# A change to a kernel

A Trainium2 kernel in Tile for eight cores. Each change is traced through the code before it is run; then its result is given, and at the end why.

## The inputs

From the reference program:

~~~python
kernel_name = 'mk_perceiver_d1_seqx_r4_c18f9a'
~~~

The reference program's inputs, by name, type and shape, before any split over the cores:

~~~text
x: bfloat16 [32, 64, 256]
ctx_1024: bfloat16 [32, 1601, 256]
L0_xattn_W_Q: bfloat16 [256, 256]
L0_xattn_b_Q: bfloat16 [256]
L0_xattn_W_K: bfloat16 [256, 256]
L0_xattn_b_K: bfloat16 [256]
L0_xattn_W_V: bfloat16 [256, 256]
L0_xattn_b_V: bfloat16 [256]
L0_xattn_W_O: bfloat16 [256, 256]
L0_xattn_b_O: bfloat16 [256]
L0_attn_Win: bfloat16 [256, 1024]
L0_attn_bin: bfloat16 [1024]
L0_attn_Wx: bfloat16 [512, 48]
L0_attn_bx: bfloat16 [48]
L0_attn_Wdt: bfloat16 [16, 512]
L0_attn_bdt: bfloat16 [512]
L0_attn_A_log: bfloat16 [512, 16]
L0_attn_Dp: bfloat16 [512]
L0_attn_Wout: bfloat16 [512, 256]
L0_attn_bout: bfloat16 [256]
L0_ffn_router_w: bfloat16 [8, 256]
L0_ffn_router_b: bfloat16 [8]
L0_ffn_w1: bfloat16 [8, 1024, 256]
L0_ffn_b1: bfloat16 [8, 1024]
L0_ffn_w2: bfloat16 [8, 256, 1024]
L0_ffn_b2: bfloat16 [8, 256]
~~~

## The kernel

This version passes the check below.

~~~python
from contextlib import nullcontext
import numpy as np
import concourse.bass as bass
from concourse import mybir
F = mybir.ActivationFunctionType
A = mybir.AluOpType
DT = mybir.dt
AX = mybir.AxisListType
ET = mybir.EngineType
ALL = ("core_a", "core_b", "hbm")
S = 1601
NT = 13
NP = 7
EPS = 1e-5
YS = 1.25
HI = (0, 1, 2, 3, 4, 5, 11, 12)
OFF = 600
D_LO, D_HI = 1e-25, 1e30
bf, f32 = DT.bfloat16, DT.float32
def input_shard_spec():
    return {"x": (ALL, None, None), "ctx_1024": (ALL, None, None)}
class Kern:
    NB = {"sc": 2, "pv": 1, "pj": 3}
    def __init__(self, tc, ins, outs):
        self.tc, self.nc, self.ins, self.outs = tc, tc.nc, ins, outs
    def ptile(self, shape, dtype, tag):
        return self.ps.tile(shape, dtype, tag=tag, name=tag, bufs=self.NB[tag])
    def static(self, shape, dtype, name, zero=False):
        t = self.wp.tile(shape, dtype, name=name)
        if zero:
            self.nc.gpsimd.memset(t[:], 0.0)
        return t
    def w2d(self, name, key, k, n, eng):
        t = self.wp.tile([128, k, n], bf, name=name)
        eng.dma_start(out=t[:], in_=self.ins[key][:, :].rearrange("(k p) n -> p k n", p=128))
        return t
    def setup_early(self):
        nc, ins = self.nc, self.ins
        nc.scalar.preload_act_table_set("natural_log_exp_and_others")
        self.slow = False
        self.dst = self.static([128, 2, 4], f32, "dst")
        xt = self.xt = self.static([128, 2, 256], bf, "xt")
        nc.sync.dma_start(out=xt[:], in_=ins["x"][:, :, :].rearrange("(t b) l d -> (b l) t d", t=2))
        self.ctxT = {}
        self.lastT = self.static([128, 2, 4], bf, "lastT")
        br = self.static([6, 128], bf, "br")
        self.load_ctx(0, pieces=((0, 512),))
        for i, nm in enumerate(["Q", "K", "V"]):
            nc.sync.dma_start(out=br[2 * i:2 * i + 2, :], in_=ins["L0_xattn_b_" + nm][:].rearrange("(k p) -> k p", p=128))
        nc.sync.dma_start_transpose(out=self.ctxT[0][:, :, 512:1600], in_=ins["ctx_1024"][0, 512:1600, :])
        consts = np.zeros((128, 148), np.float32)
        p = np.arange(128)
        consts[p, p] = 1.0
        consts[p, 128 + (p % 64) // 16] = 0.25
        consts[p, 132 + p // 64] = 1.0
        cd = nc.inline_tensor(consts, name="consts")
        cs = self.static([128, 148], f32, "cs")
        nc.gpsimd.dma_start(cs[:], cd[:, :])
        lastr = self.static([4, 256], bf, "lastr")
        nc.gpsimd.dma_start(out=lastr[:], in_=ins["ctx_1024"][:, 1600, :])
        self.wk = self.w2d("wk", "L0_xattn_W_K", 2, 256, nc.scalar)
        self.wq = self.w2d("wq", "L0_xattn_W_Q", 2, 256, nc.scalar)
        self.wv = self.w2d("wv", "L0_xattn_W_V", 2, 256, nc.scalar)
        self.warm = self.static([128, 512], bf, "warm")
        nc.vector.memset(self.warm[:], 0.0)
        wps = self.ptile([128, 512], f32, "pj")
        for i in range(9):
            nc.tensor.matmul(wps[:], lhsT=self.warm[:, 0:128], rhs=self.warm[:], start=True, stop=True)
        self.eps = self.static([128, 1], f32, "eps")
        nc.gpsimd.memset(self.eps[:], EPS)
        self.ones = self.static([128, 128], bf, "ones")
        nc.gpsimd.memset(self.ones[:], 1.0)
        self.ident = self.static([128, 128], bf, "ident")
        nc.vector.tensor_copy(self.ident[:], cs[:, 0:128])
        self.mqb = self.static([128, 4], bf, "mqb")
        nc.vector.tensor_copy(self.mqb[:], cs[:, 128:132])
        self.m2 = cs[:, 132:134]
        self.sel = self.static([128, 64], bf, "sel")
        nc.vector.tensor_tensor(self.sel[:], cs[:, 0:64], cs[:, 64:128], op=A.add)
        self.Vs = [self.static([128, NT, 8, 34], bf, f"V{i}") for i in range(2)]
        for v in self.Vs:
            nc.gpsimd.memset(v[:, :, :, 32:34], 1.0)
        self.x1 = self.static([128, 2, 256], f32, "x1")
        nc.gpsimd.tensor_copy(self.x1[:], xt[:])
        self.xns = [self.static([128, 256], bf, f"xns{i}", zero=True) for i in range(4)]
        xnT = self.static([128, 2, 256], bf, "xnT")
        for t in range(2):
            self.ln_pre(xt[:, t, :], 128, 0, self.xns[t])
        for t in range(2):
            self.ln_post(128, 0, self.xns[t], xnT[:, :, 128 * t:128 * t + 128])
        pq = self.ptile([128, 2, 256], f32, "pj")
        for k in range(2):
            for kk in range(2):
                nc.tensor.matmul(pq[:, k, :], lhsT=self.wq[:, kk, 128 * k:128 * k + 128], rhs=xnT[:, kk, :], start=(kk == 0), stop=(kk == 1))
        pt = self.ptile([128, 16], bf, "pj")
        nc.tensor.transpose(pt[:, 0:6], br[:], self.ident[0:6, 0:6])
        for k in range(2):
            nc.tensor.transpose(pt[:, 8 + 4 * k:12 + 4 * k], lastr[:, 128 * k:128 * k + 128], self.ident[0:4, 0:4])
        self.bqkv = self.static([128, 6], f32, "bqkv")
        nc.vector.tensor_copy(self.bqkv[:], pt[:, 0:6])
        nc.vector.tensor_copy(self.lastT[:].rearrange("p k b -> p (k b)"), pt[:, 8:16])
        self.fix_ctx(0)
        qT = self.qT = self.static([128, 2, 256], bf, "qT")
        self.qbd = self.static([128, 2, 4, 4, 64], bf, "qbd")
        nc.vector.tensor_tensor(qT[:], pq[:], self.bqkv[:, 0:2].unsqueeze(2).to_broadcast([128, 2, 256]), op=A.add)
        self.mk_qbd(0)
    def mk_qbd(self, b):
        for k in range(2):
            self.nc.vector.tensor_tensor(self.qbd[:, k, b], self.qT[:, k, 64 * b:64 * b + 64].unsqueeze(1).to_broadcast([128, 4, 64]), self.mqb[:].unsqueeze(2).to_broadcast([128, 4, 64]), op=A.mult)
    def load_ctx(self, b, pieces=((0, 1600),)):
        t = self.cxp.tile([128, 2, 1616], bf, tag="ctxT", name="ctxT")
        for a, z in pieces:
            self.nc.sync.dma_start_transpose(out=t[:, :, a:z], in_=self.ins["ctx_1024"][b, a:z, :])
        self.ctxT[b] = t
    def fix_ctx(self, b):
        self.nc.gpsimd.tensor_copy(self.ctxT[b][:, :, 1600:1601], self.lastT[:, :, b:b + 1])
    def setup_mid(self):
        nc, ins = self.nc, self.ins
        self.load_ctx(1)
        self.fix_ctx(1)
        self.wo = self.w2d("wo", "L0_xattn_W_O", 2, 256, nc.gpsimd)
        self.win = self.w2d("win", "L0_attn_Win", 2, 1024, nc.gpsimd)
        wxr = self.w2d("wxr", "L0_attn_Wx", 4, 48, nc.gpsimd)
        alog = self.w2d("alog", "L0_attn_A_log", 4, 16, nc.gpsimd)
        br = self.br = self.static([128, 128], bf, "br2", zero=True)
        self.bo = {}
        row = 0
        for nm, n in [("L0_attn_bin", 8), ("L0_attn_bdt", 4), ("L0_attn_Dp", 4)]:
            nc.gpsimd.dma_start(out=br[row:row + n, :], in_=ins[nm][:].rearrange("(k p) -> k p", p=128))
            self.bo[nm] = row
            row += n
        nc.gpsimd.dma_start(out=br[row:row + 64, :], in_=ins["L0_ffn_b1"][:, :].rearrange("e (k p) -> (e k) p", p=128))
        self.bo["b1"] = row
        row += 64
        nc.gpsimd.dma_start(out=br[row:row + 1, 0:16], in_=ins["L0_attn_bx"][0:16].unsqueeze(0))
        nc.gpsimd.dma_start(out=br[row:row + 1, 32:64], in_=ins["L0_attn_bx"][16:48].unsqueeze(0))
        self.bo["bx"] = row
        self.wdt = self.static([128, 512], bf, "wdt", zero=True)
        nc.gpsimd.dma_start(out=self.wdt[0:16, :], in_=ins["L0_attn_Wdt"][:, :])
        self.wx = self.static([128, 4, 128], bf, "wx", zero=True)
        nc.gpsimd.tensor_copy(self.wx[:, :, 0:16], wxr[:, :, 0:16])
        nc.gpsimd.tensor_copy(self.wx[:, :, 32:64], wxr[:, :, 16:48])
        self.bcrow = self.static([128, 3, 256], f32, "bcrow")
        nc.gpsimd.dma_start(out=self.bcrow[:, 0, :], in_=ins["L0_xattn_b_O"][:].unsqueeze(0).to_broadcast([128, 256]))
        nc.gpsimd.dma_start(out=self.bcrow[:, 1, :], in_=ins["L0_attn_bout"][:].unsqueeze(0).to_broadcast([128, 256]))
        nc.gpsimd.dma_start(out=self.bcrow[:, 2, 0:8], in_=ins["L0_ffn_router_b"][:].unsqueeze(0).to_broadcast([128, 8]))
        self.wout = self.w2d("wout", "L0_attn_Wout", 4, 256, nc.gpsimd)
        rw = self.static([8, 256], bf, "rw")
        nc.gpsimd.dma_start(out=rw[:], in_=ins["L0_ffn_router_w"][:, :])
        self.b2 = self.static([128, 256], bf, "b2", zero=True)
        nc.gpsimd.dma_start(out=self.b2[0:8, :], in_=ins["L0_ffn_b2"][:, :])
        self.oTs = [self.static([128, 2, 128], bf, f"oT{i}", zero=True) for i in range(2)]
        self.yTs = [self.static([128, 4, 128], bf, f"yT{i}", zero=True) for i in range(2)]
        self.lg = self.static([128, 16], f32, "lg")
        nc.gpsimd.memset(self.lg[:, 8:16], -3e38)
        self.m8 = self.static([128, 16], f32, "m8")
        nc.gpsimd.memset(self.m8[:, 0:8], -3e38)
        self.mr = self.static([128, 16], f32, "mr")
        self.g = self.static([128, 4], f32, "g")
        self.cf = self.static([128, 8], f32, "cf")
        self.cT = self.static([128, 256], bf, "cT")
        self.cbc = self.static([128, 8, 256], bf, "cbc")
        self.yb = self.static([128, 2, 256], bf, "yb", zero=True)
        self.cb = self.static([128, 128], bf, "cb", zero=True)
        self.dA = []
        for i in range(4):
            t = self.static([128, 16, 64], bf, f"dA{i}")
            nc.gpsimd.memset(t[:, :, 0:1], 0.0)
            self.dA.append(t)
        yield
        pt = self.ptile([128, 128], bf, "pj")
        nc.tensor.transpose(pt[:], br[:], self.ident[:])
        self.bias = self.static([128, 128], f32, "bias")
        nc.vector.tensor_copy(self.bias[:], pt[:])
        pr = self.ptile([128, 2, 8], bf, "pj")
        for k in range(2):
            nc.tensor.transpose(pr[:, k, :], rw[:, 128 * k:128 * k + 128], self.ident[0:8, 0:8])
        self.rwT = self.static([128, 2, 8], bf, "rwT")
        nc.vector.tensor_copy(self.rwT[:], pr[:])
        bvr = self.static([128, 2, 128], bf, "bvr")
        nc.vector.tensor_copy(bvr[:], self.bqkv[:, 4:6].unsqueeze(2).to_broadcast([128, 2, 128]))
        pb = self.ptile([128, 256], f32, "pj")
        for k in range(2):
            nc.tensor.matmul(pb[:], lhsT=bvr[:, k, :], rhs=self.wo[:, k, :], start=(k == 0), stop=(k == 1))
        nc.vector.tensor_tensor(self.bcrow[:, 0, :], pb[:], self.bcrow[:, 0, :], op=A.add)
        nc.vector.tensor_tensor(self.x1[:], self.x1[:], self.bcrow[:, 0, :].unsqueeze(1).to_broadcast([128, 2, 256]), op=A.add)
        aneg = self.static([128, 4, 16], f32, "aneg")
        nc.scalar.activation(aneg[:], alog[:], F.Exp)
        self.arep = self.static([128, 4, 16, 64], bf, "arep")
        for d in range(4):
            nc.gpsimd.tensor_scalar(self.arep[:, d], aneg[:, d].unsqueeze(2).to_broadcast([128, 16, 64]), -1.0, 0.0, op0=A.mult, op1=A.add)
        self.ddp = self.static([128, 4, 128], bf, "ddp")
        o = self.bo["L0_attn_Dp"]
        for d in range(4):
            nc.gpsimd.tensor_scalar(self.ddp[:, d, :], self.ident[:], self.bias[:, o + d:o + d + 1], 0.0, op0=A.mult, op1=A.add)
        self.xn3T = self.static([128, 2, 256], bf, "xn3T", zero=True)
        self.x2 = self.static([128, 2, 256], f32, "x2")
        self.res = self.static([128, 2, 260], bf, "res", zero=True)
        yield
    def load_moe(self, es):
        for e in es:
            t = self.static([128, 2, 1024], bf, f"w1_{e}")
            self.nc.sync.dma_start_transpose(out=t[:], in_=self.ins["L0_ffn_w1"][e])
            self.w1.append(t)
            t = self.static([128, 8, 256], bf, f"w2_{e}")
            self.nc.sync.dma_start_transpose(out=t[:], in_=self.ins["L0_ffn_w2"][e])
            self.w2.append(t)
    def ln_pre(self, src, n, r0, xn, newton=False):
        nc, w = self.nc, self.wk_
        st = w.tile([128, 6], f32, tag="lnst", name="lnst", bufs=2)
        mv = w.tile([128, 2], f32, tag="lnmv", name="lnmv", bufs=2)
        R = slice(r0, r0 + n)
        nc.vector.bn_stats(st[R], src)
        nc.vector.bn_aggr(mv[R], st[R])
        if newton:
            v = mv[R, 1:2]
            nc.vector.tensor_scalar(v, v, EPS, None, op0=A.add)
            yt = w.tile([128, 1], f32, tag="nwy", name="nwy")
            tt = w.tile([128, 1], f32, tag="nwt", name="nwt")
            y, q = yt[R], tt[R]
            nc.vector.tensor_scalar(q.bitcast(DT.int32), v.bitcast(DT.int32), 1, None, op0=A.arith_shift_right)
            nc.vector.tensor_scalar(y.bitcast(DT.int32), q.bitcast(DT.int32), -1.0, float(0x5F3759DF), op0=A.mult, op1=A.add)
            for _ in range(2):
                nc.vector.scalar_tensor_tensor(q, y, v, y, op0=A.mult, op1=A.mult)
                nc.vector.tensor_scalar(q, q, -0.5, 1.5, op0=A.mult, op1=A.add)
                nc.vector.tensor_tensor(y, y, q, op=A.mult)
            nc.vector.tensor_copy(v, y)
        else:
            nc.scalar.activation(mv[R, 1:2], mv[R, 1:2], F.Ln, bias=self.eps[R])
            nc.scalar.activation(mv[R, 1:2], mv[R, 1:2], F.Exp, scale=-0.5)
        nc.vector.tensor_scalar(xn[R], src, mv[R, 0:1], mv[R, 1:2], op0=A.subtract, op1=A.mult)
    def ln_post(self, n, r0, xn, dst):
        nc = self.nc
        pt = self.ptile([128, 2, n], f32, "pj")
        for k in range(2):
            nc.tensor.matmul(pt[:, k, :], lhsT=xn[:, 128 * k:128 * k + 128], rhs=self.ident[:, r0:r0 + n], start=True, stop=True)
        nc.vector.tensor_copy(dst, pt[:])
    def proj(self, b, p):
        nc = self.nc
        if p == 0:
            self.kT[b] = self.kvp.tile([128, 2, 1616], bf, tag="kT", name="kT")
            self.V[b] = self.Vs[b % 2]
        kT, V, ctxT = self.kT[b], self.V[b], self.ctxT[b]
        s0 = 256 * p
        n = min(256, S - s0)
        pk = self.ptile([128, 2, 256], f32, "pj")
        for k in range(2):
            for kk in range(2):
                nc.tensor.matmul(pk[:, k, 0:n], lhsT=self.wk[:, kk, 128 * k:128 * k + 128], rhs=ctxT[:, kk, s0:s0 + n], start=(kk == 0), stop=(kk == 1))
        nc.vector.tensor_tensor(kT[:, :, s0:s0 + n], pk[:, :, 0:n], self.bqkv[:, 2:4].unsqueeze(2).to_broadcast([128, 2, n]), op=A.add)
        pv_ = self.ptile([128, 2, 256], f32, "pj")
        m = 2 if n == 256 else 1
        for jj in range(m):
            ns = min(128, n - 128 * jj)
            for kk in range(2):
                nc.tensor.matmul(pv_[0:ns, jj, :], lhsT=ctxT[:, kk, s0 + 128 * jj:s0 + 128 * jj + ns], rhs=self.wv[:, kk, :], start=(kk == 0), stop=(kk == 1))
        nc.scalar.copy(V[0:ns, 2 * p:2 * p + m, :, 0:32], pv_[0:ns, 0:m, :].rearrange("p m (g d) -> p m g d", g=8))
    def scores(self, b, j):
        nc, kT = self.nc, self.kT[b]
        ns = min(128, S - 128 * j)
        sc = self.ptile([128, 2, 2, 256], f32, "sc")
        for k in range(2):
            for rg in range(2):
                r = slice(64 * rg, 64 * rg + 64)
                nc.tensor.matmul(sc[0:ns, rg, k, :], lhsT=kT[r, k, 128 * j:128 * j + ns], rhs=self.qbd[r, k, b, :, :].rearrange("p a b -> p (a b)"), start=True, stop=True, skip_group_check=True)
        pt = self.ptp.tile([128, 2, 2, 256], bf, tag="PT", name="PT")
        nc.scalar.activation(pt[0:ns], sc[0:ns], F.Exp)
        self.PT[b, j] = pt
    def pvmm(self, b, j):
        nc = self.nc
        ns = min(128, S - 128 * j)
        if j == 0:
            self.pv[b] = self.ptile([128, 8, 33], f32, "pv")
        pt = self.PT.pop((b, j))
        for g in range(8):
            k, i = g // 4, g % 4
            self.pvacc(b, j, g, pt[0:ns, i // 2, k, 128 * (i % 2):128 * (i % 2) + 128])
    def pvacc(self, b, j, g, pt):
        ns = min(128, S - 128 * j)
        self.nc.tensor.matmul(self.pv[b][:, g, :], lhsT=pt, rhs=self.V[b][0:ns, j, g, 0:33], start=(j == 0 and g == 0), stop=(j == NT - 1), skip_group_check=True)
    def norm(self, b):
        nc, w, pv = self.nc, self.wk_, self.pv[b]
        den = pv[:, :, 32]
        rd = w.tile([128, 8, 1], f32, tag="rd", name="rd")
        rdm = w.tile([128, 8, 2], f32, tag="rdm", name="rdm")
        om = w.tile([128, 8, 2, 16], bf, tag="om", name="om")
        nc.vector.reciprocal(rd[:, :, 0], den)
        nc.vector.tensor_tensor(rdm[:], rd[:].to_broadcast([128, 8, 2]), self.m2.unsqueeze(1).to_broadcast([128, 8, 2]), op=A.mult)
        nc.vector.tensor_tensor(om[:], pv[:, :, 0:32].rearrange("p g (h d) -> p g h d", h=2), rdm[:].unsqueeze(3).to_broadcast([128, 8, 2, 16]), op=A.mult)
        if not self.slow:
            nc.vector.tensor_reduce(self.dst[:, 0, b:b + 1], den, axis=AX.X, op=A.max)
            nc.vector.tensor_reduce(self.dst[:, 1, b:b + 1], den, axis=AX.X, op=A.min)
        po = self.ptile([128, 2, 64], f32, "pj")
        for k in range(2):
            nc.tensor.matmul(po[:, k, :], lhsT=om[:, 4 * k:4 * k + 4].rearrange("p g h d -> p (g h d)"), rhs=self.sel[:], start=True, stop=True)
        c0 = 64 * (b % 2)
        nc.vector.tensor_copy(self.oTs[b % 2][:, :, c0:c0 + 64], po[:])
    def check_range(self):
        nc, w = self.nc, self.wk_
        mm = w.tile([128, 2], f32, tag="mm", name="mm")
        bad = w.tile([128, 2], bf, tag="bad", name="bad")
        nc.vector.tensor_reduce(mm[:, 0:1], self.dst[:, 0], axis=AX.X, op=A.max)
        nc.vector.tensor_reduce(mm[:, 1:2], self.dst[:, 1], axis=AX.X, op=A.min)
        nc.vector.tensor_scalar(bad[:, 0:1], mm[:, 0:1], D_HI, None, op0=A.is_le)
        nc.vector.tensor_scalar(bad[:, 1:2], mm[:, 1:2], D_LO, None, op0=A.is_ge)
        pf = self.ptile([128, 2], f32, "pj")
        nc.tensor.matmul(pf[:], lhsT=self.ones[:], rhs=bad[:], start=True, stop=True)
        cnt = w.tile([128, 1], f32, tag="cnt", name="cnt")
        nc.vector.tensor_copy(mm[:], pf[:])
        nc.vector.tensor_tensor(cnt[:], mm[:, 0:1], mm[:, 1:2], op=A.add)
        nc.vector.tensor_scalar(self.res[:, 1, 256:257], cnt[:], -1.0, 256.0, op0=A.mult, op1=A.add)
    def recompute(self):
        nc, w = self.nc, self.wk_
        self.slow = True
        nc.vector.tensor_tensor(self.x1[:], self.xt[:], self.bcrow[:, 0, :].unsqueeze(1).to_broadcast([128, 2, 256]), op=A.add)
        for b in range(4):
            ctxT = self.ctxT[b] = self.cxp.tile([128, 2, 1616], bf, tag="ctxT", name="ctxT")
            for j in range(NT):
                ns = min(128, S - 128 * j)
                raw = self.ptp.tile([128, 2, 2, 256], bf, tag="PT", name="raw")
                rw = raw[0:ns, 0, 0, :]
                nc.sync.dma_start(out=rw, in_=self.ins["ctx_1024"][b, 128 * j:128 * j + ns, :])
                pt = self.ptile([128, 2, 128], f32, "pj")
                for k in range(2):
                    nc.tensor.matmul(pt[:, k, 0:ns], lhsT=raw[0:ns, 0, 0, 128 * k:128 * k + 128], rhs=self.ident[0:ns, 0:ns], start=True, stop=True, skip_group_check=True)
                nc.vector.tensor_copy(ctxT[:, :, 128 * j:128 * j + ns], pt[:, :, 0:ns])
            for p in range(NP):
                self.proj(b, p)
            kT = self.kT[b]
            self.pv[b] = self.ptile([128, 8, 33], f32, "pv")
            for k in range(2):
                for i in range(4):
                    r = slice(64 * (i // 2), 64 * (i // 2) + 64)
                    lq = self.qbd[r, k, b, 2 * (i % 2):2 * (i % 2) + 2, :].rearrange("p a b -> p (a b)")
                    sc = []
                    mx = w.tile([128, 4], f32, tag="mx", name="mx")
                    for c in range(2):
                        t = self.ptile([128, 2, 512], f32, "sc")
                        sc.append(t)
                        for h in range(2):
                            s0 = 1024 * c + 512 * h
                            n = min(512, S - s0)
                            nc.tensor.matmul(t[:, h, 0:n], lhsT=lq, rhs=kT[r, k, s0:s0 + n], start=True, stop=True)
                            nc.vector.tensor_reduce(mx[:, 2 * c + h:2 * c + h + 1], t[:, h, 0:n], axis=AX.X, op=A.max)
                    nm = w.tile([128, 1], f32, tag="nm", name="nm")
                    nc.vector.tensor_reduce(nm[:], mx[:], axis=AX.X, op=A.max)
                    nc.vector.tensor_scalar(nm[:], nm[:], -1.0, None, op0=A.mult)
                    P = w.tile([128, 32, 64], bf, tag="bc", name="P", bufs=2)
                    P = P[:].rearrange("p a b -> p (a b)")
                    for c in range(2):
                        for h in range(2):
                            s0 = 1024 * c + 512 * h
                            n = min(512, S - s0)
                            nc.scalar.activation(P[:, s0:s0 + n], sc[c][:, h, 0:n], F.Exp, bias=nm[:])
                    for j in range(NT):
                        ns = min(128, S - 128 * j)
                        pp = self.ptile([128, 128], f32, "pj")
                        nc.tensor.matmul(pp[0:ns, :], lhsT=P[:, 128 * j:128 * j + ns], rhs=self.ident[:], start=True, stop=True)
                        ptt = self.ptp.tile([128, 2, 2, 256], bf, tag="PT", name="PTs")
                        pt = ptt[0:ns, 0, 0, 0:128]
                        nc.vector.tensor_copy(pt, pp[0:ns, :])
                        self.pvacc(b, j, 4 * k + i, pt)
            for _ in self.ssm(b):
                pass
        for c0, n in ((0, 128), (128, 64), (192, 64)):
            for _ in self.moe(c0, n):
                pass
    def ssm(self, b):
        nc, w = self.nc, self.wk_
        r0, t = 64 * (b % 2), b // 2
        R = slice(r0, r0 + 64)
        last = b == 3
        self.norm(b)
        if last and not self.slow:
            self.check_range()
        yield 2.5
        oT = self.oTs[b % 2]
        po = self.ptile([128, 256], f32, "pj")
        for k in range(2):
            nc.tensor.matmul(po[:], lhsT=oT[:, k, :], rhs=self.wo[:, k, :], start=(k == 0), stop=(k == 1))
        nc.vector.tensor_tensor(self.x1[R, t, :], po[R], self.x1[R, t, :], op=A.add)
        xns = self.xns[b % 2]
        self.ln_pre(self.x1[R, t, :], 64, r0, xns)
        nc.gpsimd.tensor_tensor(self.x1[R, t, :], self.x1[R, t, :], self.bcrow[R, 1, :], op=A.add)
        yield 4
        xnT = w.tile([128, 2, 64], bf, tag="xn2T", name="xn2T")
        self.ln_post(64, r0, xns, xnT[:])
        yield 1
        pz = self.ptile([128, 8, 64], f32, "pj")
        for j in range(8):
            for kk in range(2):
                nc.tensor.matmul(pz[:, j, :], lhsT=self.win[:, kk, 128 * j:128 * j + 128], rhs=xnT[:, kk, :], start=(kk == 0), stop=(kk == 1))
        o = self.bo["L0_attn_bin"]
        z = w.tile([128, 8, 64], f32, tag="z", name="z")
        nc.vector.tensor_tensor(z[:], pz[:], self.bias[:, o:o + 8].unsqueeze(2).to_broadcast([128, 8, 64]), op=A.add)
        e = w.tile([128, 8, 64], f32, tag="ez", name="ez")
        xs = w.tile([128, 8, 64], bf, tag="xs", name="xs", bufs=2)
        for h in range(2):
            q = slice(4 * h, 4 * h + 4)
            nc.vector.tensor_scalar(e[:, q], z[:, q], -40.0, None, op0=A.max)
            nc.scalar.activation(e[:, q], e[:, q], F.Exp, scale=-1.0)
            nc.scalar.activation(e[:, q], e[:, q], F.Ln, bias=1.0)
            nc.scalar.activation(e[:, q], e[:, q], F.Exp, scale=-1.0)
            nc.vector.tensor_tensor(xs[:, q], z[:, q], e[:, q], op=A.mult)
        yield 4.5
        pp = self.ptile([128, 64], f32, "pj")
        for d in range(4):
            nc.tensor.matmul(pp[:], lhsT=self.wx[:, d, :], rhs=xs[:, d, :], start=(d == 0), stop=(d == 3))
        xp = w.tile([128, 64], bf, tag="xp", name="xp", bufs=2)
        o = self.bo["bx"]
        nc.vector.tensor_scalar(xp[:], pp[:], self.bias[:, o:o + 1], None, op0=A.add)
        scr = self.dram.tile([32, 64], bf, tag="scr", name="scr")
        nc.sync.dma_start(out=scr[:], in_=xp[32:64, :])
        bc = w.tile([128, 32, 64], bf, tag="bc", name="bc", bufs=2)
        nc.sync.dma_start(out=bc[:], in_=scr[:].rearrange("n t -> (n t)").unsqueeze(0).to_broadcast([128, 2048]).rearrange("p (n t) -> p n t", n=32))
        yield 1
        while b > 0 and b - 1 not in self.fronts:
            yield 0.5
        pd = self.ptile([128, 4, 64], f32, "pj")
        for d in range(4):
            nc.tensor.matmul(pd[:, d, :], lhsT=self.wdt[:, 128 * d:128 * d + 128], rhs=xp[:], start=True, stop=True)
        dx = w.tile([128, 4, 64], f32, tag="dx", name="dx")
        o = self.bo["L0_attn_bdt"]
        nc.vector.tensor_tensor(dx[:], pd[:], self.bias[:, o:o + 4].unsqueeze(2).to_broadcast([128, 4, 64]), op=A.add)
        ea = w.tile([128, 4, 64], f32, tag="ea", name="ea")
        nc.scalar.activation(ea[:], dx[:], F.Abs)
        nc.scalar.activation(ea[:], ea[:], F.Exp, scale=-1.0)
        nc.scalar.activation(ea[:], ea[:], F.Ln, bias=1.0)
        dl = w.tile([128, 4, 64], bf, tag="dl", name="dl", bufs=2)
        nc.vector.scalar_tensor_tensor(dl[:], dx[:], 0.0, ea[:], op0=A.max, op1=A.add)
        u = w.tile([128, 4, 64], bf, tag="u", name="u", bufs=2)
        nc.vector.tensor_tensor(u[:], dl[:], xs[:, 0:4, :], op=A.mult)
        fl = lambda ap: ap.rearrange("p n t -> p (n t)")
        yT = self.yTs[b % 2]
        H = {}
        yield 0
        def front(d):
            dbx = w.tile([128, 16, 64], bf, tag="dbx", name="dbx", bufs=2)
            h = H[d] = w.tile([128, 16, 64], bf, tag="h", name="h", bufs=3)
            dA = self.dA[d][:, :, 1:64]
            nc.vector.tensor_tensor(dA, dl[:, d, 1:64].unsqueeze(1).to_broadcast([128, 16, 63]), self.arep[:, d, :, 1:64], op=A.mult)
            self.lastexp = nc.scalar.activation(dA, dA, F.Exp).ins
            (nc.vector if last or d < 2 else nc.gpsimd).tensor_tensor(dbx[:], u[:, d].unsqueeze(1).to_broadcast([128, 16, 64]), bc[:, 0:16, :], op=A.mult)
            nc.vector.tensor_tensor_scan(out=fl(h[:]), data0=fl(self.dA[d][:]), data1=fl(dbx[:]), initial=0.0, op0=A.mult, op1=A.add)
            (nc.vector if last else nc.gpsimd).tensor_tensor(h[:], h[:], bc[:, 16:32, :], op=A.mult)
        def back(d):
            h = H.pop(d)
            py = self.ptile([128, 64], f32, "pj")
            for n in range(16):
                nc.tensor.matmul(py[:], lhsT=self.ident[:], rhs=h[:, n, :], start=(n == 0), stop=False)
            nc.tensor.matmul(py[:], lhsT=self.ddp[:, d, :], rhs=xs[:, d, :], start=False, stop=True)
            nc.vector.tensor_tensor(yT[:, d, R], py[:], xs[:, 4 + d, :], op=A.mult)
        front(0)
        front(1)
        yield 14
        for d in range(4):
            back(d)
            if d == 0:
                front(2)
                front(3)
                self.fronts.add(b)
            yield 4
        po = self.ptile([128, 256], f32, "pj")
        for d in range(4):
            nc.tensor.matmul(po[:], lhsT=yT[:, d, :], rhs=self.wout[:, d, :], start=(d == 0), stop=(d == 3))
        nc.vector.tensor_tensor(self.x2[R, t, :], po[R], self.x1[R, t, :], op=A.add)
        xns = self.xns[2 + b % 2]
        self.ln_pre(self.x2[R, t, :], 64, r0, xns, newton=b >= 2)
        yield 4
        c0 = 64 * b
        xT = self.xn3T[:, :, c0:c0 + 64]
        self.ln_post(64, r0, xns, xT)
        yield 1
        for _ in self.router(b):
            yield 2
        self.done.add(b)
    def router(self, b):
        nc, w = self.nc, self.wk_
        t, r0, c0 = b // 2, 64 * (b % 2), 64 * b
        R = slice(r0, r0 + 64)
        pl = self.ptile([128, 8], f32, "pj")
        for k in range(2):
            nc.tensor.matmul(pl[:], lhsT=self.xn3T[:, k, 128 * t:128 * t + 128], rhs=self.rwT[:, k, :], start=(k == 0), stop=(k == 1))
        lg, cf = self.lg, self.cf
        nc.vector.tensor_tensor(lg[R, 0:8], pl[R], self.bcrow[R, 2, 0:8], op=A.add)
        m8, mr, g = self.m8, self.mr, self.g
        nc.vector.max(m8[R, 8:16], lg[R, 0:8])
        nc.vector.tensor_copy(m8[R, 0:2], m8[R, 8:10])
        nc.vector.match_replace(out=mr[R], in_to_replace=m8[R, 0:8], in_values=lg[R], imm_value=-2e38)
        nc.vector.tensor_tensor(mr[R, 0:8], mr[R, 0:8], lg[R, 0:8], op=A.not_equal)
        d, th, g2 = g[R, 0:1], g[R, 1:2], g[R, 2:3]
        if b < 2:
            nc.vector.tensor_scalar(d, m8[R, 1:2], m8[R, 0:1], None, op0=A.subtract)
            nc.scalar.activation(d, d, F.Exp)
            nc.vector.tensor_scalar(th, d, 1.0, None, op0=A.add)
            nc.vector.reciprocal(th, th)
            nc.vector.tensor_scalar(g2, th, d, None, op0=A.mult)
            nc.vector.tensor_scalar(th, g2, -2.0, 1.0, op0=A.mult, op1=A.add)
        else:
            nc.vector.tensor_scalar(d, m8[R, 0:1], m8[R, 1:2], 0.5, op0=A.subtract, op1=A.mult)
            nc.scalar.activation(th, d, F.Tanh)
            nc.vector.tensor_scalar(g2, th, -0.5, 0.5, op0=A.mult, op1=A.add)
        nc.vector.tensor_scalar(cf[R], lg[R, 0:8], m8[R, 0:1], th, op0=A.is_ge, op1=A.mult)
        nc.vector.scalar_tensor_tensor(self.cb[R, 0:8], cf[R], g2, mr[R, 0:8], op0=A.add, op1=A.mult)
        yield
        pc = self.ptile([128, 64], f32, "pj")
        nc.tensor.matmul(pc[:], lhsT=self.cb[:], rhs=self.ident[:, R], start=True, stop=True)
        cT = self.cT[:, c0:c0 + 64]
        nc.vector.tensor_copy(cT, pc[:])
        yield
        pb = self.ptile([128, 8, 64], f32, "pj")
        for e in range(8):
            nc.tensor.matmul(pb[:, e, :], lhsT=self.ident[:, e:e + 1].to_broadcast([128, 128]), rhs=cT, start=True, stop=True)
        nc.vector.tensor_copy(self.cbc[:, :, c0:c0 + 64], pb[:])
        yield
    def moe(self, c0, n):
        nc, w = self.nc, self.wk_
        C = slice(c0, c0 + n)
        xT = self.xn3T[:, :, C]
        nf = 8
        o = self.bo["b1"]
        acc = self.ptile([128, 2, n], f32, "pv")
        for dh in range(2):
            nc.tensor.matmul(acc[:, dh, :], lhsT=self.b2[:, 128 * dh:128 * dh + 128], rhs=self.cT[:, C], start=(dh == 0), stop=False, skip_group_check=True)
        yield 0
        def up(e, f0, i):
            ph = self.ptile([128, 8, n], f32, "sc")
            hT = self.ptp.tile([128, 2, 2, 256], bf, tag="PT", name="hT")
            hT = hT[:].rearrange("p a b c -> p (a b c)")[:, 0:nf * n].rearrange("p (f n) -> p f n", f=nf)
            for f in range(nf):
                row = o + 8 * e + f0 + f
                for k in range(2):
                    c = 128 * (f0 + f)
                    nc.tensor.matmul(ph[:, f, 0:n], lhsT=self.w1[e][:, k, c:c + 128], rhs=xT[:, k, :], start=(k == 0), stop=False, skip_group_check=True)
                nc.tensor.matmul(ph[:, f, 0:n], lhsT=self.br[:], rhs=self.ident[:, row:row + 1].to_broadcast([128, n]), start=False, stop=True, skip_group_check=True)
            with self.tc.issue_after(self.lastexp):
                nc.scalar.activation(hT, ph[:, :, 0:n], F.Gelu)
            (nc.gpsimd if c0 < 192 else nc.vector).tensor_tensor(hT, hT, self.cbc[:, e, C].unsqueeze(1).to_broadcast([128, nf, n]), op=A.mult)
            return hT
        def down(e, f0, hT):
            for f in range(nf):
                for dh in range(2):
                    nc.tensor.matmul(acc[:, dh, :], lhsT=self.w2[e][:, f0 + f, 128 * dh:128 * dh + 128], rhs=hT[:, f, :], start=False, stop=(e == 7 and f0 + f == 7), skip_group_check=True)
        q = []
        i = 0
        for e in range(8):
            for f0 in range(0, 8, nf):
                q.append((e, f0, up(e, f0, i)))
                i += 1
                yield 0.8
                if len(q) > 2:
                    down(*q.pop(0))
                    yield 0.8
        for x in q:
            down(*x)
            yield 0.8
        nc.scalar.copy(self.yb[:, :, C], acc[:])
        yield 0.5
        for t in (c0 // 128,):
            po = self.ptile([128, 256], f32, "pj")
            for dh in range(2):
                nc.tensor.matmul(po[:, 128 * dh:128 * dh + 128], lhsT=self.yb[:, dh, 128 * t:128 * t + 128], rhs=self.ident[:], start=True, stop=True)
            R = slice(c0 % 128, c0 % 128 + n)
            nc.vector.tensor_tensor(self.res[R, t, 0:256], po[R], self.x2[R, t, :], op=A.add)
        yield 0
    def gather(self, t):
        tc, nc = self.tc, self.nc
        ev = self.kvp.tile([128, 2, 1616], bf, tag="kT", name="every")
        every = ev[:].rearrange("p a s -> p (a s)")[:, 0:2080].rearrange("p (r d) -> p r d", r=8)
        with tc.collective(replica_groups=[list(range(8))], shared_outs=[every], sems=1) as cc:
            (recv,) = cc.sems
            cc.remote_dma_broadcast_einops(every, self.res[:, t, :], remote_sem=recv, repeat="R p f -> S p R f")
            cc.wait_inc(recv, 16, acquire=[every])
        o = self.outs[0][:, :, :].rearrange("(r t b) l d -> t (b l) r d", r=8, t=2)
        nc.sync.dma_start(out=o[t], in_=every[:, :, 0:256])
        return every
    def tick(self, dt):
        tc = self.tc
        self.now += dt
        for it in list(self.side):
            while it[1] <= self.now:
                with tc.high_priority(offset=OFF) if it[2] in HI else nullcontext():
                    v = next(it[0], None)
                it[2] += 1
                if v is None:
                    self.side.remove(it)
                    break
                it[1] = self.now + v * YS
                self.now += 0.2
    def run(self):
        tc, nc = self.tc, self.nc
        self.kT, self.V, self.PT, self.pv = {}, {}, {}, {}
        self.side, self.now, self.fronts, self.done = [], 0.0, set(), set()
        with tc.block(schedule_with_timeline_sim=True), tc.manual_schedule(engines={ET.SP}):
            self.setup_early()
            steps = [(b, p) for b in range(4) for p in range(NP)]
            LAG = 2
            mid = self.setup_mid()
            next(mid)
            self.w1, self.w2 = [], []
            self.load_moe(range(0, 3))
            LEAD = 2
            for i in range(LEAD):
                self.proj(*steps[i])
            for i, (b, p) in enumerate(steps):
                tiles = [j for j in (2 * p, 2 * p + 1) if j < NT]
                self.scores(b, tiles[0])
                self.tick(0.8)
                if i + LEAD < len(steps):
                    nb, np_ = steps[i + LEAD]
                    if np_ == 0 and nb >= 2:
                        self.load_ctx(nb)
                        self.fix_ctx(nb)
                        if nb == 2:
                            self.load_moe(range(3, 8))
                    self.proj(nb, np_)
                    self.tick(1)
                if i == 5:
                    next(mid)
                if i == 2:
                    for qb in range(1, 4):
                        self.mk_qbd(qb)
                if len(tiles) > 1:
                    self.scores(b, tiles[1])
                    self.tick(0.8)
                if i >= LAG:
                    lb, lp = steps[i - LAG]
                    for j in (2 * lp, 2 * lp + 1):
                        if j < NT:
                            self.pvmm(lb, j)
                            self.tick(0.4)
                    if lp == NP - 1:
                        self.side.append([self.ssm(lb), self.now, 0])
            for lb, lp in steps[-LAG:]:
                for j in (2 * lp, 2 * lp + 1):
                    if j < NT:
                        self.pvmm(lb, j)
            self.side.append([self.ssm(3), self.now, 0])
            while 3 not in self.fronts:
                self.tick(0.5)
            for v in self.moe(0, 128):
                self.tick(v)
            while 2 not in self.done:
                self.tick(0.5)
            for v in self.moe(128, 64):
                self.tick(v)
            while self.side:
                self.tick(0.5)
            self.gather(0)
            for v in self.moe(192, 64):
                pass
            every = self.gather(1)
            flag = self.static([1, 1], DT.int32, "flag")
            fl = self.wk_.tile([1, 1], f32, tag="fl", name="fl")
            nc.vector.tensor_reduce(fl[:], every[0:1, :, 256:257], axis=AX.XY, op=A.add)
            nc.vector.tensor_copy(flag[:], fl[:])
        unsafe = nc.values_load(flag[:], min_val=0, max_val=4096)
        with tc.If(unsafe != 0):
            self.recompute()
            self.gather(0)
            self.gather(1)
def kernel(tc, ins, outs):
    K = Kern(tc, ins, outs)
    with tc.tile_pool(name="wp", bufs=1) as K.wp, tc.tile_pool(name="kvp", bufs=2) as K.kvp, \
         tc.tile_pool(name="ptp", bufs=5) as K.ptp, tc.tile_pool(name="cxp", bufs=2) as K.cxp, \
         tc.tile_pool(name="wk", bufs=1) as K.wk_, tc.tile_pool(name="dr", bufs=2, space=bass.MemoryType.DRAM) as K.dram, \
         tc.tile_pool(name="ps", bufs=1, space=bass.MemoryType.PSUM) as K.ps:
        K.run()
~~~

## The check

Each version is built for the chip and then run in the instruction-level simulator with its race detector on. The run must end, and the outputs must be finite and agree with the reference within bounds. A version can fail by a data race, a semaphore race, a deadlock, NaN or inf, wrong values, a read of memory that it has not written, or a refusal by the build. The simulator fills memory that was never written with NaN and refuses most reads of bytes that still belong to an earlier tile. Tile gives a tile its slot at its first write; tiles of one tag take their slots in the order in which the code first writes them, while other ready work may be reordered; a deadlock over slots is found when the kernel is built.

## Change 1, to the kernel above

~~~diff
--- before.py
+++ after.py
@@ -12,7 +12,7 @@
 NT = 13
 NP = 7
 EPS = 1e-5
-YS = 1.25
+YS = 1.45
 HI = (0, 1, 2, 3, 4, 5, 11, 12)
 OFF = 600
 D_LO, D_HI = 1e-25, 1e30
@@ -452,7 +452,7 @@
             nc.vector.tensor_tensor(yT[:, d, R], py[:], xs[:, 4 + d, :], op=A.mult)
         front(0)
         front(1)
-        yield 14
+        yield 17
         for d in range(4):
             back(d)
             if d == 0:
~~~

### Trace

1. Hunk 1 sets `YS` from 1.25 to 1.45. It is read only in `tick`, in `it[1] = self.now + v * YS`. Hunk 2 changes `yield 14` to `yield 17` after `front(0)`, `front(1)` in `ssm`. No tile shape, dtype, index, semaphore or `bufs` count changes. What moves is the order in which the generators `ssm(b)` interleave with `proj`, `scores`, `pvmm` and `moe`, so the tags shared across them (`pj` 3, `pv` 1, `sc` 2, `PT` 5, `kT` 2, and the bufs=1, 2 and 3 tags of `wk`) are the places to test.

2. Size of the shift. The pause after the fronts was 14 × 1.25 = 17.5 units and becomes 17 × 1.45 = 24.65. The numeric yields before it are 2.5+4+1+4.5+1+0 = 13, so 16.25 becomes 18.85. After it come 4 × 4 + 4 + 1 + 3 × 2 = 27, so 33.75 becomes 39.15. A whole `ssm` grows from about 67.5 to about 82.65 units, plus 0.2 per step.

3. Batch spacing. A full step ticks 0.8+1+0.8+0.4+0.4 = 3.4; the seven steps of a batch lack one score and one pv tick between them, so a batch is about 6 × 3.4 + 2.2 = 22.6, plus 0.2 per side step. Thus `ssm(b)` overlaps `ssm(b+1)` and more, before and after the change. Does a third generator come alive at once, and does that break a tag?

4. `while b > 0 and b - 1 not in self.fronts: yield 0.5` holds batch b until batch b-1 has run `front(2)`, `front(3)`. For b=0 this is at about 18.85 + 24.65 = 43.5 plus 0.2s, against 33.75 earlier. `ssm(1)` starts about 25 later and reaches the wait about 44 after that start's base, so it is barely held. For b=1 fronts end near 25+43.5 = 68.5 or later; `ssm(2)` reaches its wait near 69. The gate still orders `dA`, `dbx`, `h`.

5. Tag `h`, bufs=3, with 4 tiles per batch. `front(0)`, `front(1)`, `back(0)`, `front(2)`, `front(3)`: the fourth h needs h0, freed by `back(0)`, coded earlier. With the next batch, its h0 takes the slot of this batch's h1, whose reader `back(1)` may be coded later. Batch b+1 may pass the gate once `fronts` holds b, with `back(1)` only 4 × 1.45 = 5.8 units away.

6. Could that be a deadlock? `front(0)` of b+1 would stall DVE at `h` writes waiting for `back(1)` of b. `back(1)` needs PE matmuls and a DVE multiply into `yT`. DVE here is scheduled by Tile, as `manual_schedule` names only `ET.SP`; other ready work is reordered. `back(1)` needs a `pj` slot, and `pj` first writes follow code order. Between the front of b+1 and `back(1)` of b, a `pj` tile that itself depends on the stalled h would close a cycle. After passing the gate, b+1 makes `pd`, then fronts, then pauses 24.65; its `back(0)` `py` comes much later than `back(1)` of b. No cycle; a longer pause widens this margin.

7. `xs` has bufs=2, allocated before the gate and read through `back(3)`. `ssm(b+2)` needs the slot of b's `xs`. xs of batch 2 is written at about 2 × 25 + 7.5 × 1.45 = 61, while batch 0 finishes `back(3)` near 43.5 + 3 × 5.8 = 61. That is close. If coded before batch 0's last back, batch 2's `xs` waits for `back(2)`/`back(3)`, which need `pj` slots coded afterwards. The next `pj` after xs is `pp` at `yield 4.5` = 6.5 units later, whose matmul reads `xs`. By then `back(3)` of 0 must be coded.

8. Refining: `now` gains 0.2 per side step, shifting main-loop starts later too. Starts are nearer 26 apart, putting batch 2's xs near 63 to 64 and `pp` near 70. Batch 0's `back(3)` falls near 62 to 63. Either order leaves `pp` after `back(3)`. `bc`, allocated with `pp`, is read only by fronts, done by then.

9. Batch 3: its `xs` lands near 89 against batch 1's `back(3)` near 88 to 90, its `pp` 6.5 later. The margin holds similarly. The bufs=1 `z` and `ez` are consumed within one segment.

10. State shared between parities includes `oTs`, `yTs`, `xns[2+b%2]`. `yTs[b%2]` of b+2 is written in its back, long after b's `wout`. `lg`, `m8`, `cb` are half-rows, tracked by Tile.

11. Does `moe(0,128)` read `xn3T`, `cbc`, `cT` before batch 1 wrote them? It starts only after `while 3 not in self.fronts`. Batch 1 finishes near 26 + 83 + several = 112; batch 3's fronts need the gate on 2 and its own 24.65 pause, near 78 + 44 + several = 124 or later. Batch 1 is coded first by roughly 10 units. Previously: 92 against 110. The margin remains, and gate delays push batch 3 later. `moe(128,64)` waits on `done` for 2, `moe(192,64)` on an empty `side`.

12. The riskiest places are batch 2's and 3's `xs` slots and `moe(0,128)` after batch 1's router; the 6.5-unit gap to `pp` and the fronts chain close them. The forecast is a pass, with a residual deadlock chance from the slim `xs` margin.

Verdict before the run: it passes the check (chance of passing: 69 in 100).

### Result

The version deadlocked.

~~~text
concourse.bass_interp.DeadlockException: Deadlock detected!
Tile xs_1972 (needed by I-1977, InstTensorTensor from kernel.py::404) is waiting for a slot of tag 'xs' (without tag= or offset=, a tile's tag is its name) of pool 'wk' (bufs=2); all of that tag's slots are held by xs_1295, xs_1748.
Tile h_1941 (needed by I-1945, InstTensorScalarPtr from kernel.py::444) is waiting for a slot of tag 'h' (without tag= or offset=, a tile's tag is its name) of pool 'wk' (bufs=3); all of that tag's slots are held by h_1905, h_1912, h_1934.
Tile dbx_2123 (needed by I-2127, InstTensorTensor from kernel.py::443) is waiting for a slot of tag 'dbx' (without tag= or offset=, a tile's tag is its name) of pool 'wk' (bufs=2); all of that tag's slots are held by dbx_1940, dbx_2116.
If the tiles on a line above must be live at the same time, raise bufs= for their tag or give some of them another tag.
Core 0, ins I-1946, InstTensorTensor from kernel.py::445 deadlocked waiting for instruction I-1945, InstTensorScalarPtr from kernel.py::444 to complete in instruction I-1946
Core 0, ins I-2026, InstMatmult from kernel.py::408 deadlocked waiting for instruction I-1977, InstTensorTensor from kernel.py::404 to complete in instruction I-2026
Core 0, ins I-2027, InstMatmult from kernel.py::408 deadlocked waiting for instruction I-1977, InstTensorTensor from kernel.py::404 to complete in instruction I-2027
Core 0, ins I-2027, InstMatmult from kernel.py::408 deadlocked waiting for instruction I-2026, InstMatmult from kernel.py::408 to start in instruction I-2027
Core 0, ins I-2028, InstMatmult from kernel.py::408 deadlocked waiting for instruction I-2027, InstMatmult from kernel.py::408 to start in instruction I-2028
Core 0, ins I-2031, InstTensorScalarPtr from kernel.py::411 deadlocked waiting for instruction I-2029, InstMatmult from kernel.py::408 to complete in instruction I-2031
Core 0, ins I-2033, InstDMACopy from kernel.py::413 deadlocked waitin
~~~

## Trying a fix

The ids spell out the order: `xs_1295`, `xs_1748`, `xs_1972` belong to batches 1, 2, 3. `h_1905`, `h_1912` are batch 1's `front(2)`, `front(3)`; `h_1934`, `h_1941` open batch 2. Only about 14.2 units of ticks, plus 0.2s, separate the starts of `ssm(2)` and `ssm(3)`, not 25 as step 9 assumes. Both lengthened waits push batch 1's `back(2)` and `back(3)` behind batch 3's `pp` matmuls I-2026 to I-2029. Their `pj` tile `py` must follow `pp`; `pp` needs `xs_1972`; that slot needs `xs_1295`, read until `back(3)`. `h_1941` waits for `back(2)`; `dbx_2123` follows from it. Three `xs` generations live at once, so a third slot is needed. It keeps both new pauses. More `h` slots would leave this cycle. The message's end is cut.

~~~diff
--- before.py
+++ after.py
@@ -395,5 +395,5 @@
         nc.vector.tensor_tensor(z[:], pz[:], self.bias[:, o:o + 8].unsqueeze(2).to_broadcast([128, 8, 64]), op=A.add)
         e = w.tile([128, 8, 64], f32, tag="ez", name="ez")
-        xs = w.tile([128, 8, 64], bf, tag="xs", name="xs", bufs=2)
+        xs = w.tile([128, 8, 64], bf, tag="xs", name="xs", bufs=3)
         for h in range(2):
             q = slice(4 * h, 4 * h + 4)
~~~

Batch 3 then takes batch 0's `xs` slot, whose `back(3)` is coded earlier, so `pp` and the later `py` tiles proceed and free `h`. `dl`, `u`, `xp` and `bc` of batch 1 have all readers coded before batch 3 needs them. The new slot costs 1024 bytes per partition; a count of the tiles gives about 209664 of about 212,800 bytes used before it, so it should fit. The risks are that tight total and a later order hidden by this stop. Chance of passing: 86 in 100.

The patched version passed the check.

The pass confirms that a third `xs` slot removes the reported cycle; it was not run on a chip. The patch cures the fault, adds no order and keeps both lengthened waits, at 1024 bytes per partition. Holding `ssm(3)` before `xs` until batch 1's `back(3)` is another place, untested. "not 25 as step 9 assumes" is inexact: step 9's "near 89" rests on step 8's "nearer 26 apart". Neither wait was tested alone.

## Why change 1 failed

The rule that decides is the one stated for Tile in the check: tiles of one tag are first written in the order in which the code writes them. `py` and `pp` share the tag `pj`, so their code order counts even when `py` has its inputs ready.

Without the 0.2 increments and counted from the start of `ssm(1)`, `pp` of batch 3 falls at 36.8 + 12 × 1.25 = 51.8 before the change, behind batch 1's `back(3)` at 48.75. That small margin protected two `xs` slots. After the change `pp` falls at 54.2 and `back(3)` at about 62.9, of which about 2 units are batch 1's wait at the `fronts` gate.

On a chip. The build stops while the instructions are being ordered, so no program exists and nothing reaches a chip.

The trace in hindsight. Step 9 is the false one: "`xs` lands near 89 against batch 1's `back(3)` near 88 to 90, its `pp` 6.5 later. The margin holds similarly." It gave `ssm(3)` the usual batch spacing. The closing loop `for lb, lp in steps[-LAG:]` calls `pvmm` with no `tick`, and the last two steps have no `proj` tick. Between the appends of `ssm(2)` and `ssm(3)` only steps 23 to 27 tick: 3.4 + 3.4 + 3.4 + 2.4 + 1.6 = 14.2.

Step 7 had built the right cycle, and step 8 closed it rightly for batch 2, whose start does follow the usual spacing; step 12 rested on step 9. Step 6's "No cycle" looked at `h` alone and left out batch 3's `pp`, coded before `back(2)`. Step 11 used the same late start for batch 3, but its conclusion that `moe(0,128)` comes after batch 1's router agrees with the pass of the patched version.

To carry over. When a change stretches the delays between interleaved generators that share slot tags, recompute each generator's start from the ticks actually executed, the shortened tail of the loop included. Then compare the code position of every stalled tile in a shared tag with the instruction that frees its input's slot.
